# A change to a kernel

A Trainium2 kernel in Tile for eight cores. Each change is traced through the code before it is run; then its result is given, and at the end why.

## The inputs

From the reference program:

~~~python
kernel_name = 'mk_rec_standalone_d1_rec_r8_3a41ec'
~~~

The reference program's inputs, by name, type and shape, before any split over the cores:

~~~text
r_x: bfloat16 [512, 32, 128]
r_noise: bfloat16 [512, 32, 8]
L0_rec_ln1_w: bfloat16 [128]
L0_rec_ln1_b: bfloat16 [128]
L0_rec_ln2_w: bfloat16 [128]
L0_rec_ln2_b: bfloat16 [128]
L0_rec_Wq: bfloat16 [4, 128, 32]
L0_rec_Wk: bfloat16 [4, 128, 32]
L0_rec_Wv: bfloat16 [4, 128, 32]
L0_rec_Wo: bfloat16 [128, 128]
L0_rec_bo: bfloat16 [128]
L0_rec_Wr: bfloat16 [128, 8]
L0_rec_br: bfloat16 [8]
L0_rec_Wn: bfloat16 [128, 8]
L0_rec_bn: bfloat16 [8]
L0_rec_Wsk: bfloat16 [128, 1]
L0_rec_bsk: bfloat16 [1]
L0_rec_W1: bfloat16 [8, 128, 512]
L0_rec_b1: bfloat16 [8, 512]
L0_rec_W2: bfloat16 [8, 512, 128]
L0_rec_b2: bfloat16 [8, 128]
~~~

## The kernel

This version passes the check below. Lines that stand in the diff are not repeated here, as marked.

~~~python
# ... lines 1 to 5 stand in the diff
AX = mybir.AxisListType
BF, FP = dt.bfloat16, dt.float32
# ... lines 8 to 16 stand in the diff
def input_shard_spec():
    return {"r_x": (SH, None, None), "r_noise": (SH, None, None)}
def kernel(tc, ins, outs):
    nc = tc.nc
    L = lambda n: ins["L0_rec_" + n][:]
    with tc.tile_pool(name="const", bufs=1) as cp, \
         tc.tile_pool(name="work", bufs=2) as wp, \
         tc.tile_pool(name="psA", bufs=1, space=bass.MemoryType.PSUM) as psA, \
         tc.tile_pool(name="psB", bufs=4, space=bass.MemoryType.PSUM) as psB:
# ... lines 26 to 69 stand in the diff
        nc.gpsimd.memset(epst[:], EPS)
        ones = cp.tile([128, 128], BF, name="ones")
        nc.gpsimd.memset(ones[:], 1.0)
        ident = cp.tile([128, 128], BF, name="ident")
        nc.gpsimd.affine_select(out=ident[:], in_=ones[:], pattern=[[-1, 128]], compare_op=A.is_equal, fill=0.0, base=0, channel_multiplier=1)
        zer = cp.tile([128, 128], BF, name="zer")
        nc.gpsimd.memset(zer[:], 0.0)
        mask = cp.tile([128, 4, 32], BF, name="mask")
        for b in range(4):
            nc.gpsimd.affine_select(out=mask[b * 32:(b + 1) * 32], in_=zer[b * 32:(b + 1) * 32].rearrange("p (j k) -> p j k", j=4),
                                    pattern=[[0, 4], [-1, 32]], compare_op=A.is_ge, fill=-1e30, base=0, channel_multiplier=1)
        on16 = cp.tile([128, 128], H16, name="on16")
        nc.gpsimd.memset(on16[:], 1.0)
# ... lines 83 to 96 stand in the diff
        nc.vector.tensor_scalar(out=pr_i[:, 0:1], in0=pidx[:], scalar1=15, scalar2=None, op0=A.bitwise_and)
        nc.vector.tensor_scalar(out=pr_i[:, 1:2], in0=pidx[:], scalar1=4, scalar2=None, op0=A.logical_shift_right)
        pr_f = cp.tile([128, 2], FP, name="pr_f")
        nc.vector.tensor_copy(pr_f[:], pr_i[:])
        rep16 = cp.tile([128, 8, 16], H16, name="rep16")
        nc.vector.tensor_scalar(out=rep16[:], in0=ior[:].unsqueeze(1).broadcast_to([128, 8, 16]), scalar1=pr_f[:, 0:1], scalar2=None, op0=A.is_equal)
        bmask = cp.tile([128, 8], H16, name="bmask")
        nc.vector.tensor_scalar(out=bmask[:], in0=ior[:, 0:8], scalar1=pr_f[:, 1:2], scalar2=None, op0=A.is_equal)
        Mall = cp.tile([128, NW, 5, 8], BF, name="Mall")
        nc.gpsimd.memset(Mall[:], 0.0)
        Rall = cp.tile([128, NW, 5, 8], FP, name="Rall")
        x1all = cp.tile([128, NW, 4, 128], FP, name="x1all")
        nxall = cp.tile([128, NW, 512], BF, name="nxall")
# ... lines 110 to 117 stand in the diff
                nc.vector.bn_stats(out=st[:, i], in_=src[:, i])
            for i in range(4):
                nc.vector.bn_aggr(out=mv[:, i], in_=st[:, i])
            rs = wp.tile([128, 4], FP, name="rs")
# ... lines 122 to 128 stand in the diff
                nc.tensor.transpose(out=p[:, i * 128:(i + 1) * 128], in_=src[:, i], identity=ident[:])
            o = out.rearrange("c (q i) -> c i q", i=4) if perm else out.rearrange("c (i q) -> c i q", i=4)
# ... lines 131 to 139 stand in the diff
                nc.tensor.matmul(p[:], lhsT=t[:].rearrange("c h s -> c (h s)"), rhs=hT[:], start=True, stop=True)
                s = wp.tile([128, 512], BF, name=n)
# ... lines 142 to 196 stand in the diff
                nc.tensor.matmul(pr[:, i, 0:17], lhsT=nxT[:, i * 128:(i + 1) * 128], rhs=Wr[:], start=False, stop=True, skip_group_check=True)
            rt = wp.tile([128, 4, 17], FP, name="rt")
            nc.vector.tensor_copy(rt[:], pr[:, :, 0:17])
            t1 = wp.tile([128, 4, 8], FP, name="t1")
            nc.scalar.activation(t1[:], rt[:, :, 8:16], F.Abs)
            nc.scalar.activation(t1[:], t1[:], F.Exp, scale=-1.0)
            nc.scalar.activation(t1[:], t1[:], F.Ln, bias=1.0)
            ny = wp.tile([128, 4, 8], FP, name="ny")
# ... lines 205 to 210 stand in the diff
            nc.vector.tensor_reduce(out=m1[:], in_=ny[:], axis=AX.X, op=A.max)
            E = eall[:, w]
            nc.vector.tensor_tensor(out=E[:, 0], in0=ny[:], in1=bc(m1), op=A.is_ge)
            nk = wp.tile([128, 4, 8], FP, name="nk")
            nc.vector.scalar_tensor_tensor(out=nk[:], in0=E[:, 0], scalar=-1e30, in1=ny[:], op0=A.mult, op1=A.add)
            nc.vector.tensor_reduce(out=m2[:], in_=nk[:], axis=AX.X, op=A.max)
            nc.vector.tensor_tensor(out=E[:, 1], in0=nk[:], in1=bc(m2), op=A.is_ge)
            ns = wp.tile([128, 4], FP, name="ns")
            nc.vector.tensor_scalar(out=ns[:], in0=rt[:, :, 16], scalar1=0.0, scalar2=None, op0=A.is_le)
            g = wp.tile([128, 2, 4], FP, name="g")
            d = wp.tile([128, 4], FP, name="d")
            nc.vector.tensor_tensor(out=d[:], in0=m2[:], in1=m1[:], op=A.subtract)
            nc.scalar.activation(d[:], d[:], F.Exp)
            s1 = wp.tile([128, 4], FP, name="s1")
            nc.vector.tensor_scalar(out=s1[:], in0=d[:], scalar1=1.0, scalar2=None, op0=A.add)
            nc.vector.reciprocal(s1[:], s1[:])
            nc.vector.tensor_tensor(out=g[:, 0], in0=ns[:], in1=s1[:], op=A.mult)
            nc.vector.tensor_tensor(out=g[:, 1], in0=g[:, 0], in1=d[:], op=A.mult)
# ... lines 229 to 234 stand in the diff
            for i in range(4):
                nc.tensor.matmul(pkv[:, i + 1:5], lhsT=ones[:], rhs=Mall[:, w, i:i + 1].broadcast_to([128, 4 - i, 8]), start=False, stop=(i == 3), skip_group_check=True)
# ... lines 237 to 313 stand in the diff
            nc.vector.tensor_tensor(out=G[:], in0=eall[:, w, 0], in1=gov[:, w, 0].unsqueeze(2).broadcast_to([128, 4, 8]), op=A.mult)
            nc.vector.tensor_tensor(out=t2[:], in0=eall[:, w, 1], in1=gov[:, w, 1].unsqueeze(2).broadcast_to([128, 4, 8]), op=A.mult)
            nc.vector.tensor_tensor(out=G[:], in0=G[:], in1=t2[:], op=A.add)
            for e in range(8):
# ... lines 318 to 324 stand in the diff
                        nc.scalar.activation(hh[:, k], p[:], F.Relu, bias=b1f[:, e, k:k + 1])
                py = fb[2 + e % 2][:].rearrange("p (i c) -> p i c", i=4)
                for i in range(4):
                    nc.tensor.matmul(py[:, i], lhsT=ones[0:1, :], rhs=b2r[:, e * 128:(e + 1) * 128], start=True, stop=False, skip_group_check=True)
                    for k in range(4):
# ... lines 330 to 343 stand in the diff
        nc.vector.tensor_copy(flgi[:], flg[:])
        rv = nc.values_load(flgi[0:1, 0:1])
        fb = [psB.tile([128, 512], FP, name="mmp") for _ in range(4)]
        fb += [cp.tile([128, 4, 512], BF, name="fbh"), cp.tile([128, 4, 8], FP, name="fbG"), cp.tile([128, 4, 8], FP, name="fbt")]
# ... lines 348 to 361 stand in the diff
~~~

## The check

Each version is built for the chip and then run in the instruction-level simulator with its race detector on. The run must end, and the outputs must be finite and agree with the reference within bounds. A version can fail by a data race, a semaphore race, a deadlock, NaN or inf, wrong values, a read of memory that it has not written, or a refusal by the build. The simulator fills memory that was never written with NaN and refuses most reads of bytes that still belong to an earlier tile. Tile gives a tile its slot at its first write; tiles of one tag take their slots in the order in which the code first writes them, while other ready work may be reordered; a deadlock over slots is found when the kernel is built. The race detector takes semaphore waits and drains, with what follows from them, as order. Queue order serves between TensorE's matmuls and transposes, except in the row-tile case below; on another engine it does not order a compute instruction's write after an earlier compute instruction's read, whatever the distance. It also counts as data races, when nothing orders them, two engines on one PSUM bank and 32-partition quadrant, reads included; two matmuls from different row tiles of one tiling mode into one bank and quadrant; and two Pool instructions in which different Q7 cores both read or both write the same 16 partitions, the cores being counted from each operand's start partition. A wait on an engine's compute instruction covers its earlier compute instructions. Most reads of SBUF or PSUM bytes last written under another tensor's name are refused, padding included.

## Change 1, to the kernel above

~~~diff
--- before.py
+++ after.py
@@ -1,5 +1,4 @@
 from concourse import mybir, bass
-from concourse.kernels.custom_comms.mesh import tile_mesh_allgather_device
 dt = mybir.dt
 A = mybir.AluOpType
 F = mybir.ActivationFunctionType
@@ -8,9 +7,10 @@
 SH = ("core_a", "core_b", "hbm")
 NW = 4
 EPS = 1e-5
-CAP = 96
+CAP = 192
 NS = 8 * CAP
 NQ = NS // 16
+CQ = CAP // 16
 HC = NS // 2
 H16, I32, U16 = dt.float16, dt.int32, dt.uint16
 SCALE = 128.0 ** -0.5
@@ -26,44 +26,55 @@
         nc.scalar.preload_act_table_set("natural_log_exp_and_others")
         x = cp.tile([128, NW, 4, 128], BF, name="x")
         xs = ins["r_x"].rearrange("b t c -> (b t) c").rearrange("(w p i) c -> p w i c", w=NW, p=128)
-        for w in range(NW):
-            nc.sync.dma_start(out=x[:, w], in_=xs[:, w])
         Wq = cp.tile([128, 4, 32], BF, name="Wq")
         Wk = cp.tile([128, 4, 32], BF, name="Wk")
         Wv = cp.tile([128, 4, 32], BF, name="Wv")
-        for t, n in ((Wq, "Wq"), (Wk, "Wk"), (Wv, "Wv")):
-            nc.scalar.dma_start(out=t[:], in_=L(n).rearrange("h c s -> c h s"))
         vec = cp.tile([128, 4], BF, name="vec")
-        for j, n in enumerate(("ln1_w", "ln1_b", "ln2_w", "ln2_b")):
-            nc.scalar.dma_start(out=vec[:, j:j + 1], in_=L(n).rearrange("(c o) -> c o", o=1))
         Wo = cp.tile([128, 128], BF, name="Wo")
-        nc.scalar.dma_start(out=Wo[:], in_=L("Wo"))
         Wr = cp.tile([128, 17], BF, name="Wr")
-        nc.scalar.dma_start(out=Wr[:, 0:8], in_=L("Wr"))
-        nc.scalar.dma_start(out=Wr[:, 8:16], in_=L("Wn"))
-        nc.scalar.dma_start(out=Wr[:, 16:17], in_=L("Wsk"))
         rows = cp.tile([1, 128 + 17], BF, name="rows")
-        row = lambda n: L(n).rearrange("(o c) -> o c", o=1)
-        nc.scalar.dma_start(out=rows[:, 0:128], in_=row("bo"))
-        nc.scalar.dma_start(out=rows[:, 128:136], in_=row("br"))
-        nc.scalar.dma_start(out=rows[:, 136:144], in_=row("bn"))
-        nc.scalar.dma_start(out=rows[:, 144:145], in_=row("bsk"))
         noi = cp.tile([128, NW, 4, 8], BF, name="noi")
-        nc.sync.dma_start(out=noi[:], in_=ins["r_noise"].rearrange("b t e -> (b t) e").rearrange("(w p i) e -> p w i e", w=NW, p=128))
         W1 = cp.tile([128, 8, 512], BF, name="W1")
         W2 = cp.tile([128, 8, 4, 128], BF, name="W2")
-        nc.sync.dma_start(out=W1[:], in_=L("W1").rearrange("e c f -> c e f"))
-        nc.sync.dma_start(out=W2[:], in_=L("W2").rearrange("e (k p) c -> p e k c", p=128))
         b1 = cp.tile([128, 8, 4], BF, name="b1")
+        b2 = cp.tile([128, 8], BF, name="b2")
         b2r = cp.tile([1, 8 * 128], BF, name="b2r")
-        nc.sync.dma_start(out=b1[:], in_=L("b1").rearrange("e (k p) -> p e k", p=128), allow_slow_non_contiguous=True)
-        nc.sync.dma_start(out=b2r[:], in_=L("b2").rearrange("(o e) c -> o (e c)", o=1))
-        b2 = cp.tile([128, 8], BF, name="b2")
-        nc.sync.dma_start(out=b2[:], in_=L("b2").rearrange("e c -> c e"), allow_slow_non_contiguous=True)
+        row = lambda n: L(n).rearrange("(o c) -> o c", o=1)
+        col = lambda n: L(n).rearrange("(c o) -> c o", o=1)
+        sp = lambda o, i: nc.sync.dma_start(out=o, in_=i, allow_slow_non_contiguous=True)
+        po = lambda o, i: nc.gpsimd.dma_start(out=o, in_=i, allow_slow_non_contiguous=True)
+        sp(x[:, 0], xs[:, 0])
+        sp(Wq[:], L("Wq").rearrange("h c s -> c h s"))
+        sp(vec[:, 0:1], col("ln1_w"))
+        sp(vec[:, 1:2], col("ln1_b"))
+        sp(Wk[:], L("Wk").rearrange("h c s -> c h s"))
+        sp(Wv[:], L("Wv").rearrange("h c s -> c h s"))
+        sp(x[:, 1], xs[:, 1])
+        sp(Wo[:], L("Wo"))
+        sp(rows[:, 0:128], row("bo"))
+        sp(vec[:, 2:3], col("ln2_w"))
+        sp(vec[:, 3:4], col("ln2_b"))
+        sp(Wr[:, 0:8], L("Wr"))
+        sp(Wr[:, 8:16], L("Wn"))
+        sp(Wr[:, 16:17], L("Wsk"))
+        sp(rows[:, 128:136], row("br"))
+        sp(rows[:, 136:144], row("bn"))
+        sp(rows[:, 144:145], row("bsk"))
+        sp(noi[:], ins["r_noise"].rearrange("b t e -> (b t) e").rearrange("(w p i) e -> p w i e", w=NW, p=128))
+        sp(b1[:], L("b1").rearrange("e (p k) -> p e k", k=4))
+        sp(b2[:], L("b2").rearrange("e c -> c e"))
+        sp(x[:, 2], xs[:, 2])
+        for h in range(2):
+            sp(W1[:, h * 4:h * 4 + 4], L("W1")[h * 4:h * 4 + 4].rearrange("e c f -> c e f"))
+        for h in range(2):
+            sp(W2[:, h * 4:h * 4 + 4], L("W2")[h * 4:h * 4 + 4].rearrange("e (p k) c -> p e k c", k=4))
+        sp(x[:, 3], xs[:, 3])
+        sp(b2r[:], L("b2").rearrange("(o e) c -> o (e c)", o=1))
         b2f = cp.tile([128, 8], FP, name="b2f")
         nc.vector.tensor_copy(b2f[:], b2[:])
         vecf = cp.tile([128, 4], FP, name="vecf")
-        nc.vector.tensor_copy(vecf[:], vec[:])
+        nc.vector.tensor_copy(vecf[:, 0:2], vec[:, 0:2])
+        nc.vector.tensor_copy(vecf[:, 2:4], vec[:, 2:4])
         b1f = cp.tile([128, 8, 4], FP, name="b1f")
         nc.vector.tensor_copy(b1f[:], b1[:])
         epst = cp.tile([128, 1], FP, name="epst")
@@ -83,14 +94,12 @@
         id16 = ident
         tri = cp.tile([128, 128], BF, name="tri")
         nc.gpsimd.affine_select(out=tri[:], in_=ones[:], pattern=[[1, 128]], compare_op=A.is_gt, fill=0.0, base=0, channel_multiplier=-1)
-        ioq = cp.tile([128, NS // 16], H16, name="ioq")
-        nc.gpsimd.iota(ioq[:], [[1, NS // 16]], base=1, channel_multiplier=0, allow_small_or_imprecise_dtypes=True)
         ior = cp.tile([128, 16], H16, name="ior")
         nc.gpsimd.iota(ior[:], [[1, 16]], base=0, channel_multiplier=0, allow_small_or_imprecise_dtypes=True)
         tokc = cp.tile([128, 2, 4], H16, name="tokc")
         nc.gpsimd.iota(tokc[:], [[0, 2], [128, 4]], base=0, channel_multiplier=1, allow_small_or_imprecise_dtypes=True)
         ebase = cp.tile([128, 8], FP, name="ebase")
-        nc.gpsimd.iota(ebase[:], [[CAP, 8]], base=16, channel_multiplier=0, allow_small_or_imprecise_dtypes=True)
+        nc.gpsimd.iota(ebase[:], [[256, 8]], base=0, channel_multiplier=0, allow_small_or_imprecise_dtypes=True)
         pidx = cp.tile([128, 1], I32, name="pidx")
         nc.gpsimd.iota(pidx[:], [[0, 1]], base=0, channel_multiplier=1)
         pr_i = cp.tile([128, 2], I32, name="pr_i")
@@ -110,8 +119,10 @@
         gall = cp.tile([128, NW, 2, 4], FP, name="gall")
         gov = cp.tile([128, NW, 2, 4], FP, name="gov")
         eall = cp.tile([128, NW, 2, 4, 8], FP, name="eall")
-        mine = cp.tile([128, NW * 512], BF, name="mine")
-        def layernorm(src, dst):
+        mine = [cp.tile([128, 4, 128], BF, name="mine%d" % w) for w in range(NW)]
+        ev = [cp.tile([128, 8, 512], BF, name="ev%d" % w) for w in range(NW)]
+        of = outs[0].rearrange("b t c -> (b t) c").rearrange("(r w p i) c -> w p r (i c)", r=8, w=NW, p=128)
+        def layernorm(src, dst, eng):
             st = wp.tile([128, 4, 6], FP, name="st")
             mv = wp.tile([128, 4, 2], FP, name="mv")
             for i in range(4):
@@ -122,7 +133,7 @@
             nc.scalar.activation(rs[:], mv[:, :, 1], F.Ln, bias=epst[:])
             nc.scalar.activation(rs[:], rs[:], F.Exp, scale=-0.5)
             for i in range(4):
-                nc.vector.tensor_scalar(out=dst[:, i], in0=src[:, i], scalar1=mv[:, i, 0:1], scalar2=rs[:, i:i + 1], op0=A.subtract, op1=A.mult)
+                eng.tensor_scalar(out=dst[:, i], in0=src[:, i], scalar1=mv[:, i, 0:1], scalar2=rs[:, i:i + 1], op0=A.subtract, op1=A.mult)
         def transp(src, out, wcol, bcol, perm):
             p = psB.tile([128, 1024], BF, name="mmp")
             for i in range(4):
@@ -131,9 +142,11 @@
             nc.scalar.activation(o, p[:, 0:512].rearrange("c (i q) -> c i q", i=4), F.Identity, bias=vecf[:, bcol:bcol + 1], scale=vecf[:, wcol:wcol + 1])
         def pre(w):
             ln = wp.tile([128, 4, 128], BF, name="ln")
-            layernorm(x[:, w], ln)
+            layernorm(x[:, w], ln, nc.gpsimd if w else nc.vector)
+            yield
             hT = wp.tile([128, 512], BF, name="hT")
             transp(ln, hT[:], 0, 1, True)
+            yield
             qk = []
             for t, n in ((Wq, "qT"), (Wk, "kT")):
                 p = psB.tile([128, 512], FP, name="mmp")
@@ -142,55 +155,69 @@
                 nc.scalar.activation(s[:], p[:], F.Copy)
                 qk.append(s)
             qT, kT = qk
+            yield
             pv = psB.tile([128, 512], FP, name="mmp")[:].rearrange("p (i c) -> p i c", i=4)
             for j in range(4):
                 nc.tensor.matmul(pv[:, j], lhsT=hT[:, j * 128:(j + 1) * 128], rhs=Wv[:].rearrange("c h s -> c (h s)"), start=True, stop=True)
             v = wp.tile([128, 4, 128], BF, name="v")
             nc.scalar.activation(v[:], pv, F.Copy)
-            sc = psA.tile([128, 4, 512], FP, name="att")
-            for h in range(4):
-                nc.tensor.matmul(sc[:, h, 0:128], lhsT=ident[:], rhs=mask[:].rearrange("p j k -> p (j k)"), start=True, stop=False, skip_group_check=True)
-            for j in range(4):
+            yield
+            sc = psA.tile([128, 2, 512], FP, name="att")
+            for hp in range(2):
+              for h in range(2):
+                nc.tensor.matmul(sc[:, h, hp * 128:hp * 128 + 128], lhsT=ident[:], rhs=mask[:].rearrange("p j k -> p (j k)"), start=True, stop=False, skip_group_check=True)
+              for j in range(4):
                 for b in range(4):
-                    for h in range(4):
+                    for h in (hp * 2, hp * 2 + 1):
                         c = j * 128 + b * 32
-                        nc.tensor.matmul(sc[b * 32:(b + 1) * 32, h, j * 32:(j + 1) * 32], lhsT=qT[h * 32:(h + 1) * 32, c:c + 32],
+                        nc.tensor.matmul(sc[b * 32:(b + 1) * 32, h % 2, hp * 128 + j * 32:hp * 128 + (j + 1) * 32], lhsT=qT[h * 32:(h + 1) * 32, c:c + 32],
                                          rhs=kT[h * 32:(h + 1) * 32, c:c + 32], start=False, stop=True, skip_group_check=True, tile_position=(h * 32, b * 32))
-            scv = sc[:, :, 0:128].rearrange("p h (j k) -> p h j k", j=4)
-            mx = wp.tile([128, 4, 4], FP, name="mx")
+            yield
+            scv = sc[:, :, 0:256].rearrange("p h (j k) -> p h j k", j=8)
+            mx = wp.tile([128, 2, 8], FP, name="mx")
             nc.vector.tensor_reduce(out=mx[:], in_=scv, axis=AX.X, op=A.max)
-            dlt = wp.tile([128, 4, 4, 32], FP, name="dlt")
-            nc.vector.tensor_tensor(out=dlt[:], in0=scv, in1=mx[:].unsqueeze(3).broadcast_to([128, 4, 4, 32]), op=A.subtract)
-            pe = wp.tile([128, 4, 4, 32], BF, name="pe")
+            yield
+            dlt = wp.tile([128, 2, 8, 32], FP, name="dlt")
+            nc.vector.tensor_tensor(out=dlt[:], in0=scv, in1=mx[:].unsqueeze(3).broadcast_to([128, 2, 8, 32]), op=A.subtract)
+            pe = wp.tile([128, 2, 8, 32], BF, name="pe")
             nc.scalar.activation(pe[:], dlt[:], F.Exp, scale=SCALE)
-            sm = wp.tile([128, 4, 4], FP, name="sm")
+            yield
+            sm = wp.tile([128, 2, 8], FP, name="sm")
             nc.vector.tensor_reduce(out=sm[:], in_=pe[:], axis=AX.X, op=A.add)
-            rc = wp.tile([128, 4, 4], BF, name="rc")
+            rc = wp.tile([128, 2, 8], BF, name="rc")
             with nc.allow_low_precision("softmax normaliser"):
                 nc.vector.reciprocal(rc[:], sm[:])
-            pn = wp.tile([128, 4, 4, 32], BF, name="pn")
-            nc.gpsimd.tensor_tensor(out=pn[:], in0=pe[:], in1=rc[:].unsqueeze(3).broadcast_to([128, 4, 4, 32]), op=A.mult)
-            pT = wp.tile([128, 4, 4, 32], BF, name="pT")
+            pn = wp.tile([128, 2, 8, 32], BF, name="pn")
+            nc.gpsimd.tensor_tensor(out=pn[:], in0=pe[:], in1=rc[:].unsqueeze(3).broadcast_to([128, 2, 8, 32]), op=A.mult)
+            pT = wp.tile([128, 2, 8, 32], BF, name="pT")
             nc.vector.transpose(out=pT[:].rearrange("p h j q -> p (h j q)"), in_=pn[:].rearrange("p h j q -> p (h j q)"))
-            av = psA.tile([128, 4, 512], FP, name="att")
-            for j in range(4):
-                for h in range(4):
-                    for b in range(4):
-                        nc.tensor.matmul(av[h * 32:(h + 1) * 32, b, j * 32:(j + 1) * 32], lhsT=v[b * 32:(b + 1) * 32, j, h * 32:(h + 1) * 32],
-                                         rhs=pT[b * 32:(b + 1) * 32, h, j], start=True, stop=True, skip_group_check=True, tile_position=(b * 32, h * 32))
+            yield
+            av = psA.tile([128, 2, 512], FP, name="att")
+            px = psB.tile([128, 512], FP, name="mmp")[:].rearrange("p (i c) -> p i c", i=4)
+            for bp in range(2):
+                for j in range(4):
+                    for h in range(4):
+                        for b in (bp * 2, bp * 2 + 1):
+                            nc.tensor.matmul(av[h * 32:(h + 1) * 32, b % 2, bp * 128 + j * 32:bp * 128 + (j + 1) * 32], lhsT=v[b * 32:(b + 1) * 32, j, h * 32:(h + 1) * 32],
+                                             rhs=pT[b * 32:(b + 1) * 32, h % 2, h // 2 * 4 + j], start=True, stop=True, skip_group_check=True, tile_position=(b * 32, h * 32))
+                if bp == 0:
+                    nc.tensor.matmul(px, lhsT=ident[:], rhs=x[:, w], start=True, stop=False, skip_group_check=True)
+            yield
             aT = wp.tile([128, 512], BF, name="aT")
-            nc.scalar.activation(aT[:].rearrange("c (j b q) -> c b j q", j=4, b=4), av[:, :, 0:128].rearrange("c b (j q) -> c b j q", j=4), F.Copy)
-            px = psB.tile([128, 512], FP, name="mmp")[:].rearrange("p (i c) -> p i c", i=4)
-            nc.tensor.matmul(px, lhsT=ident[:], rhs=x[:, w], start=True, stop=False, skip_group_check=True)
+            for bp in range(2):
+                nc.scalar.activation(aT[:].rearrange("c (j a b q) -> c a b j q", j=4, a=2, b=2)[:, bp], av[:, :, bp * 128:bp * 128 + 128].rearrange("c b (j q) -> c b j q", j=4), F.Copy)
             for i in range(4):
                 nc.tensor.matmul(px[:, i], lhsT=ones[0:1, :], rhs=rows[:, 0:128], start=False, stop=False, skip_group_check=True)
                 nc.tensor.matmul(px[:, i], lhsT=aT[:].rearrange("c (q i) -> c i q", i=4)[:, i], rhs=Wo[:], start=False, stop=True, skip_group_check=True)
+            yield
             x1 = x1all[:, w]
             nc.scalar.activation(x1, px, F.Copy)
             ln2 = wp.tile([128, 4, 128], BF, name="ln")
-            layernorm(x1, ln2)
+            layernorm(x1, ln2, nc.vector)
+            yield
             nxT = nxall[:, w]
             transp(ln2, nxT, 2, 3, False)
+            yield
             pr = psB.tile([128, 512], FP, name="mmp")[:].rearrange("p (i c) -> p i c", i=4)
             for i in range(4):
                 nc.tensor.matmul(pr[:, i, 0:17], lhsT=ones[0:1, :], rhs=rows[:, 128:145], start=True, stop=False, skip_group_check=True)
@@ -205,6 +232,7 @@
             nc.vector.scalar_tensor_tensor(out=ny[:], in0=rt[:, :, 8:16], scalar=0.0, in1=t1[:], op0=A.max, op1=A.add)
             nc.vector.tensor_tensor(out=ny[:], in0=ny[:], in1=noi[:, w], op=A.mult)
             nc.vector.tensor_tensor(out=ny[:], in0=ny[:], in1=rt[:, :, 0:8], op=A.add)
+            yield
             m1 = wp.tile([128, 4], FP, name="m1")
             m2 = wp.tile([128, 4], FP, name="m2")
             bc = lambda t: t[:].unsqueeze(2).broadcast_to([128, 4, 8])
@@ -229,6 +257,7 @@
             En = wp.tile([128, 2, 4, 8], FP, name="En")
             nc.vector.tensor_tensor(out=En[:], in0=E, in1=ns[:].unsqueeze(1).unsqueeze(3).broadcast_to([128, 2, 4, 8]), op=A.mult)
             nc.vector.tensor_tensor(out=Mall[:, w, 0:4], in0=En[:, 0], in1=En[:, 1], op=A.add)
+            yield
             pk = psB.tile([128, 512], FP, name="mmp")
             pkv = pk[:, 0:40].rearrange("p (i e) -> p i e", i=5)
             nc.tensor.matmul(pkv, lhsT=tri[:], rhs=Mall[:, w], start=True, stop=False, skip_group_check=True)
@@ -237,77 +266,85 @@
             R = Rall[:, w]
             nc.vector.tensor_copy(R, pkv)
             T = wp.tile([128, 4, 8], FP, name="T")
-            nc.vector.tensor_tensor(out=T[:], in0=R[:, 0:4], in1=ebase[:].unsqueeze(1).broadcast_to([128, 4, 8]), op=A.add)
-            nc.vector.scalar_tensor_tensor(out=T[:], in0=R[:, 0:4], scalar=float(CAP), in1=T[:], op0=A.is_lt, op1=A.mult)
-            nc.vector.tensor_tensor(out=En[:], in0=En[:], in1=T[:].unsqueeze(1).broadcast_to([128, 2, 4, 8]), op=A.mult)
-            sl = wp.tile([128, 2, 4], FP, name="sl")
-            nc.vector.tensor_reduce(out=sl[:], in_=En[:], axis=AX.X, op=A.add)
-            nc.vector.scalar_tensor_tensor(out=gall[:, w], in0=sl[:], scalar=0.0, in1=g[:], op0=A.is_gt, op1=A.mult)
+            nc.vector.scalar_tensor_tensor(out=T[:], in0=R[:, 0:4], scalar=255.0, in1=ebase[:].unsqueeze(1).broadcast_to([128, 4, 8]), op0=A.min, op1=A.add)
+            Ev = wp.tile([128, 2, 4, 8], FP, name="Ev")
+            nc.vector.tensor_tensor(out=Ev[:], in0=E, in1=T[:].unsqueeze(1).broadcast_to([128, 2, 4, 8]), op=A.mult)
+            si = wp.tile([128, 2, 4], I32, name="si")
+            with nc.allow_low_precision("integers below 2048"):
+                nc.vector.tensor_reduce(out=si[:], in_=Ev[:], axis=AX.X, op=A.add)
+            yield
+            qi = wp.tile([128, 3, 2, 4], I32, name="qi")
+            nc.vector.tensor_scalar(out=qi[:, 0], in0=si[:], scalar1=4, scalar2=15, op0=A.logical_shift_right, op1=A.bitwise_and)
+            nc.vector.tensor_scalar(out=qi[:, 1], in0=si[:], scalar1=15, scalar2=None, op0=A.bitwise_and)
+            nc.vector.tensor_scalar(out=qi[:, 2], in0=si[:], scalar1=8, scalar2=None, op0=A.logical_shift_right)
+            qf = wp.tile([128, 2, 2, 4], H16, name="qf")
+            nc.vector.tensor_copy(qf[:], qi[:, 0:2])
+            Or = wp.tile([128, 2, 4, 16], H16, name="Or")
+            O12 = wp.tile([128, 2, 4, CQ], H16, name="O12")
+            shp = [128, 2, 4, CQ]
+            nc.vector.tensor_tensor(out=O12[:], in0=ior[:, 0:CQ].unsqueeze(1).unsqueeze(1).broadcast_to(shp), in1=qf[:, 0].unsqueeze(3).broadcast_to(shp), op=A.is_equal)
+            Oq = wp.tile([128, 8, 8, CQ], H16, name="Oq")
+            shp = [128, 8, 8, CQ]
+            nc.gpsimd.tensor_tensor(out=Oq[:], in0=O12[:].rearrange("p k i q -> p (k i) q").unsqueeze(2).broadcast_to(shp),
+                                    in1=En[:].rearrange("p k i e -> p (k i) e").unsqueeze(3).broadcast_to(shp), op=A.mult)
+            shp = [128, 2, 4, 16]
+            nc.vector.tensor_tensor(out=Or[:], in0=ior[:].unsqueeze(1).unsqueeze(1).broadcast_to(shp), in1=qf[:, 1].unsqueeze(3).broadcast_to(shp), op=A.is_equal)
+            nc.vector.tensor_tensor(out=Or[:], in0=Or[:], in1=tokc[:].unsqueeze(3).broadcast_to(shp), op=A.mult)
+            slg = wp.tile([128, 2, 4], FP, name="slg")
+            nc.vector.scalar_tensor_tensor(out=slg[:], in0=qi[:, 2], scalar=float(CAP - 256), in1=si[:], op0=A.mult, op1=A.add)
+            sb = wp.tile([128, 2, 4, 8], H16, name="sb")
+            nc.vector.scalar_tensor_tensor(out=sb[:].rearrange("p k i g -> p (k i) g"), in0=slg[:].rearrange("p k i -> p (k i)").unsqueeze(2).broadcast_to([128, 8, 8]), scalar=float(NS - 1), in1=bmask[:].unsqueeze(1).broadcast_to([128, 8, 8]), op0=A.min, op1=A.mult)
+            nc.vector.scalar_tensor_tensor(out=gall[:, w], in0=qi[:, 0], scalar=float(CQ), in1=g[:], op0=A.is_lt, op1=A.mult)
             nc.vector.tensor_tensor(out=gov[:, w], in0=g[:], in1=gall[:, w], op=A.subtract)
-            si = wp.tile([128, 2, 4], I32, name="si")
-            nc.vector.tensor_copy(si[:], sl[:])
-            qi = wp.tile([128, 2, 4], I32, name="qi")
-            nc.vector.tensor_scalar(out=qi[:], in0=si[:], scalar1=4, scalar2=None, op0=A.logical_shift_right)
-            nc.vector.tensor_scalar(out=si[:], in0=si[:], scalar1=15, scalar2=None, op0=A.bitwise_and)
-            qf = wp.tile([128, 2, 4], H16, name="qf")
-            rf = wp.tile([128, 2, 4], H16, name="rf")
-            nc.vector.tensor_copy(qf[:], qi[:])
-            nc.vector.tensor_copy(rf[:], si[:])
-            Oq = wp.tile([128, 2, 4, NS // 16], H16, name="Oq")
-            shp = [128, 2, 4, NS // 16]
-            nc.vector.tensor_tensor(out=Oq[:], in0=ioq[:].unsqueeze(1).unsqueeze(1).broadcast_to(shp), in1=qf[:].unsqueeze(3).broadcast_to(shp), op=A.is_equal)
-            Or = wp.tile([128, 2, 4, 16], H16, name="Or")
-            shp = [128, 2, 4, 16]
-            nc.vector.tensor_tensor(out=Or[:], in0=ior[:].unsqueeze(1).unsqueeze(1).broadcast_to(shp), in1=rf[:].unsqueeze(3).broadcast_to(shp), op=A.is_equal)
-            Ow = wp.tile([128, 8, 8, 16], H16, name="Ow")
-            shp = [128, 8, 8, 16]
-            nc.vector.tensor_tensor(out=Ow[:], in0=Or[:].rearrange("p k i r -> p (k i) r").unsqueeze(2).broadcast_to(shp),
-                                    in1=tokc[:].rearrange("p k i -> p (k i)").unsqueeze(2).unsqueeze(3).broadcast_to(shp), op=A.mult)
-            slg = wp.tile([128, 2, 4], H16, name="slg")
-            nc.vector.tensor_scalar(out=slg[:], in0=sl[:], scalar1=-16.0, scalar2=0.0, op0=A.add, op1=A.max)
-            sb = wp.tile([128, 2, 4, 8], H16, name="sb")
-            nc.vector.tensor_tensor(out=sb[:], in0=slg[:].unsqueeze(3).broadcast_to([128, 2, 4, 8]), in1=bmask[:].unsqueeze(1).unsqueeze(1).broadcast_to([128, 2, 4, 8]), op=A.mult)
+            yield
             pi = psB.tile([128, 512], FP, name="mmp")
             rpl = rep16[:].rearrange("p a b -> p (a b)")
-            nc.tensor.matmul(pi[:, NQ:NQ + 64], lhsT=rpl, rhs=sb[:].rearrange("p k i g -> p (k i g)"), start=True, stop=True, skip_group_check=True)
             for k in range(2):
                 for i in range(4):
-                    nc.tensor.matmul(pi[:, 0:NS // 16], lhsT=Ow[:, k * 4 + i].rearrange("p a b -> p (a b)"), rhs=Oq[:, k, i], start=(k + i == 0), stop=(k + i == 4), skip_group_check=True)
+                    nc.tensor.matmul(pi[0:16, 256:256 + NQ], lhsT=Or[:, k, i], rhs=Oq[:, k * 4 + i].rearrange("p e q -> p (e q)"), start=(k + i == 0), stop=(k + i == 4), skip_group_check=True)
+            i16 = wp.tile([16, NQ], H16, name="i16")
+            nc.vector.tensor_copy(i16[:], pi[0:16, 256:256 + NQ])
+            nc.tensor.matmul(pi[:, 0:NQ], lhsT=rpl[0:16, :], rhs=i16[:], start=True, stop=True, skip_group_check=True)
+            nc.tensor.matmul(pi[:, NQ:NQ + 64], lhsT=rpl, rhs=sb[:].rearrange("p k i g -> p (k i g)"), start=True, stop=True, skip_group_check=True)
             ix = wp.tile([128, 176], U16, name="ix", bufs=4)
             nc.vector.memset(ix[:, NQ + 64:NQ + 80], 0)
             nc.vector.tensor_copy(ix[:, 0:NQ + 64], pi[:, 0:NQ + 64])
-            return ix
-        def ffn(w, ix):
+            ixs[w] = ix
+        def ffn(w):
+            ix = ixs[w]
             xg = wp.tile([128, 2, HC], BF, name="xg")
             for k in range(2):
                 nc.gpsimd.indirect_copy(xg[:, k].unsqueeze(2), nxall[:, w].unsqueeze(2), ix[:, k * HC // 16:(k + 1) * HC // 16], i_know_this_is_slow=True)
             y = wp.tile([128, NS], BF, name="y", bufs=4)
+            ys[w] = y
+            yield
             for e in range(8):
                 hh = wp.tile([128, 4, CAP], BF, name="hh")
                 for k in range(4):
                     if k % 2 == 0:
                         p = psB.tile([128, 512], FP, name="mmp")
                     ps = p[:, k % 2 * 256:k % 2 * 256 + CAP]
-                    nc.tensor.matmul(ps, lhsT=W1[:, e, k * 128:(k + 1) * 128], rhs=xg[:, e // 4, e % 4 * CAP:(e % 4 + 1) * CAP], start=True, stop=True, skip_group_check=True)
-                    if k % 2:
-                        nc.vector.tensor_scalar(out=hh[:, k], in0=ps, scalar1=b1f[:, e, k:k + 1], scalar2=0.0, op0=A.add, op1=A.max)
-                    else:
-                        nc.scalar.activation(hh[:, k], ps, F.Relu, bias=b1f[:, e, k:k + 1])
+                    nc.tensor.matmul(ps, lhsT=W1[:, e].rearrange("c (p k) -> c k p", k=4)[:, k], rhs=xg[:, e // 4, e % 4 * CAP:(e % 4 + 1) * CAP], start=True, stop=True, skip_group_check=True)
+                    nc.scalar.activation(hh[:, k], ps, F.Relu, bias=b1f[:, e, k:k + 1])
                 py = psB.tile([128, 512], FP, name="mmp")
                 for k in range(4):
                     nc.tensor.matmul(py[:, 0:CAP], lhsT=W2[:, e, k], rhs=hh[:, k], start=(k == 0), stop=(k == 3), skip_group_check=True)
-                nc.scalar.activation(y[:, e * CAP:(e + 1) * CAP], py[:, 0:CAP], F.Identity, bias=b2f[:, e:e + 1])
-            return y
-        def combine(w, ix, y):
+                nc.vector.tensor_scalar(out=y[:, e * CAP:(e + 1) * CAP], in0=py[:, 0:CAP], scalar1=b2f[:, e:e + 1], scalar2=None, op0=A.add)
+                yield
+        def combine(w):
+            ix, y = ixs[w], ys[w]
             yg = wp.tile([128, 2, 516], BF, name="yg")
-            ov = mine[:].rearrange("p (w i c) -> p w i c", w=NW, i=4)
             for k in range(2):
                 nc.gpsimd.indirect_copy(yg[:, k].unsqueeze(2), y[:].unsqueeze(2), ix[:, NQ + k * 32:NQ + k * 32 + 33], i_know_this_is_slow=True)
                 p = psB.tile([128, 1024], BF, name="mmp")
                 for i in range(4):
                     nc.tensor.transpose(out=p[:, i * 128:(i + 1) * 128], in_=yg[:, k, i * 128:(i + 1) * 128], identity=ident[:])
                 for i in range(4):
-                    nc.vector.scalar_tensor_tensor(out=(x1all[:, w, i] if k == 0 else ov[:, w, i]), in0=p[:, i * 128:(i + 1) * 128], scalar=gall[:, w, k, i:i + 1], in1=x1all[:, w, i], op0=A.mult, op1=A.add)
+                    nc.vector.scalar_tensor_tensor(out=(x1all[:, w, i] if k == 0 else mine[w][:, i]), in0=p[:, i * 128:(i + 1) * 128], scalar=gall[:, w, k, i:i + 1], in1=x1all[:, w, i], op0=A.mult, op1=A.add)
+            cc.remote_dma_broadcast_einops(ev[w][:], mine[w][:].rearrange("p i c -> p (i c)"), remote_sem=cc.sems[w], repeat="R p f -> S p R f")
+        def store(w):
+            cc.wait_inc(cc.sems[w], 16, acquire=[ev[w][:]])
+            nc.sync.dma_start(out=of[w], in_=ev[w][:])
         def dense(w, fb):
             G = fb[5]
             t2 = fb[6]
@@ -318,7 +355,7 @@
                 hh = fb[4]
                 for k in range(4):
                     p = fb[k % 2]
-                    nc.tensor.matmul(p[:], lhsT=W1[:, e, k * 128:(k + 1) * 128], rhs=nxall[:, w], start=True, stop=True)
+                    nc.tensor.matmul(p[:], lhsT=W1[:, e].rearrange("c (p k) -> c k p", k=4)[:, k], rhs=nxall[:, w], start=True, stop=True)
                     if k % 2:
                         nc.vector.tensor_scalar(out=hh[:, k], in0=p[:], scalar1=b1f[:, e, k:k + 1], scalar2=0.0, op0=A.add, op1=A.max)
                     else:
@@ -330,14 +367,34 @@
                         nc.tensor.matmul(py[:, i], lhsT=hh[:, k, i * 128:(i + 1) * 128], rhs=W2[:, e, k], start=False, stop=(k == 3), skip_group_check=True)
                 for i in range(4):
                     nc.vector.scalar_tensor_tensor(out=x1all[:, w, i], in0=py[:, i], scalar=G[:, i, e:e + 1], in1=x1all[:, w, i], op0=A.mult, op1=A.add)
-        ix = {}
-        y = {}
-        ix[0] = pre(0)
-        ix[1] = pre(1)
-        y[0] = ffn(0, ix[0])
-        ix[2] = pre(2)
-        y[1] = ffn(1, ix[1])
-        ix[3] = pre(3)
+        ixs, ys = {}, {}
+        cm = tc.collective(replica_groups=[list(range(8))], shared_outs=[e[:] for e in ev], sems=NW)
+        cc = cm.__enter__()
+        def run(active, stop=lambda: False, queue=()):
+            queue = list(queue)
+            while active and not stop():
+                for gkey in list(active):
+                    try:
+                        next(active[gkey])
+                    except StopIteration:
+                        del active[gkey]
+                        done.add(gkey)
+                for item in list(queue):
+                    need, key, mk = item
+                    if need(done):
+                        active[key] = mk()
+                        queue.remove(item)
+            return queue
+        done = set()
+        act = {"p0": pre(0)}
+        tick = [0]
+        q = [(lambda d: True, "p1", lambda: pre(1)),
+             (lambda d: "p0" in d, "p2", lambda: pre(2)), (lambda d: "p0" in d, "m0", lambda: ffn(0)),
+             (lambda d: "p1" in d, "p3", lambda: pre(3)), (lambda d: "p1" in d and "m0" in d, "m1", lambda: ffn(1)),
+             (lambda d: "p2" in d and "m1" in d, "m2", lambda: ffn(2))]
+        for _ in range(5):
+            next(act["p0"])
+        q = run(act, lambda: "p3" in done, q)
         flg = cp.tile([128, 1], FP, name="flg")
         flgi = cp.tile([128, 1], I32, name="flgi")
         nc.vector.tensor_reduce(out=flg[:], in_=Rall[:, :, 4], axis=AX.XY, op=A.max)
@@ -348,14 +405,15 @@
         with tc.If(rv > CAP):
             for w in range(NW):
                 dense(w, fb)
-        combine(0, ix[0], y[0])
-        y[2] = ffn(2, ix[2])
-        combine(1, ix[1], y[1])
-        y[3] = ffn(3, ix[3])
-        combine(2, ix[2], y[2])
-        combine(3, ix[3], y[3])
-        ev = cp.tile([128, 8, NW * 512], BF, name="ev")
-        tile_mesh_allgather_device(tc, ev[:], mine[:], "R p f -> S p R f", replica_groups=[list(range(8))])
-        of = outs[0].rearrange("b t c -> (b t) c").rearrange("(r w p i) c -> p r w (i c)", r=8, w=NW, p=128)
-        for r in range(8):
-            nc.sync.dma_start(out=of[:, r], in_=ev[:, r].rearrange("p (w f) -> p w f", w=NW))
+        if "m1" not in done and "m1" not in act:
+            act["m1"] = ffn(1)
+        combine(0)
+        run({"m1": act["m1"]} if "m1" in act else {})
+        for w in (2, 3):
+            combine(w - 1)
+            m = act.get("m%d" % w) or ffn(w)
+            run({"m": m})
+        combine(3)
+        for w in range(NW):
+            store(w)
+        cm.__exit__(None, None, None)
~~~

### Trace

**Step 1. The hunks in order.**
- Constants: CAP 192, so NS = 1536, NQ = 96, CQ = 12, HC = 768. The allgather import goes.
- - Loads: all on the sync queue, with W2 and b1 split as `(p k)`.
- `ioq` is gone and `ebase` becomes 256·e. `mine` and `ev` become four tiles each.
- `layernorm` takes an engine, which is GpSimd for w > 0.
- `pre` becomes a generator. `att` shrinks to two banks, with heads and b packed in pairs. `px` moves between the two `av` halves.
- Routing is rewritten: `si`, `qi`, `O12`, `Oq`, `Or`, `i16`, `slg`, `sb`.
- - `ffn` and `combine` take results from dictionaries. A collective is opened with four semaphores, and a driver `run` interleaves the generators.

**Step 2. Loads and weight layout.** Is the hidden index consistent? b1 uses f = 4p + k, W1 is read as `rearrange("c (p k) -> c k p", k=4)[:, k]`, and W2 is loaded `"e (p k) c -> p e k c"`. All three agree, and `dense` uses the same W1 view. `vecf` is written in halves 0:2 and 2:4, both before use. Every loaded tile keeps its writer, and `po` is never called.

**Step 3. Score matmuls.** `sc` holds two banks. For hp = 0, head 0 goes to bank 0 from row tile 0 and head 1 to bank 1 from row tile 32. For hp = 1, head 2 goes to bank 0 from row tile 64. Heads 0 and 2 thus meet in one bank and quadrant from different row tiles.

Does anything order them? Between the halves stand the mask matmuls with `lhsT=ident[:]`, a full 128-row tile into the same two banks. Queue order holds from head 0 to that matmul, and from it to head 2. All of them touch the same banks of one tensor, and head 2 accumulates onto the mask's columns.

Does the second mask's `start=True` hurt the first half? The Trainium skill says that it clears the bank's bits and not its data. Half 0 is already complete by then, and columns 128:256 have their bits set afresh. The accumulation is right.

**Step 4. The `av` matmuls.** For bp = 0, b = 0 and 1 go to banks 0 and 1. For bp = 1, b = 2 (row tile 64) goes to bank 0, in the same quadrants as b = 0. The Trainium skill's PSUM page says that software must synchronise different row tiles in one bank. Here the separator is `if bp == 0: nc.tensor.matmul(px, lhsT=ident[:], rhs=x[:, w], ...)`, again a full-array matmul, which gives order by queue if it stays between the halves.

Does it stay? `px` shares no tensor with `av` and does not need `pT`, so no data edge pins it. If it were issued before the first half, or held for an `mmp` slot until after the second, b = 0 and b = 2 would be unordered. In code order it lies between them, and priority follows code order.

On the slot side, `mmp` has four. In w = 0, `px` is preceded by the other generator's transpose tile, whose life is short. One `px` is held for two rounds (steps 9 to 11), leaving three slots, so a long delay is unlikely. A hoist while TensorE waits on `pT` remains possible. This is the open risk.

**Step 5. Softmax indices.** Column hp·128 + j·32 becomes index hp·4 + j in the `j=8` view. The V product reads `pT[..., h % 2, h // 2 * 4 + j]`, which matches. `aT` is viewed `(j a b q)` and filled at a = bp, so token order is j, b, q as before.

**Step 6. Routing by numbers.** T = min(R, 255) + 256e. Expert 3, rank 37 gives si = 805; qi0 = (805 >> 4) & 15 = 2, qi1 = 5, qi2 = 3. slg = 3·(−64) + 805 = 613 = 3·192 + 37, as required. Rank 200 gives qi0 = 12, matches none of 0..11, and `gall` is zero by `is_lt` with CQ; slg is capped at 1535, so the gather stays inside `y`. All 1536 columns of `y` are written, so zero times them is finite. Skipped tokens have En = 0 and g = 0. fp16 holds integers to 2048 exactly.

**Step 7. The index PSUM tile.** The matmuls fill `pi[0:16, 256:352]` with `start` at k + i = 0 and `stop` at 4. `i16` then copies it, and `rpl[0:16, :]` spreads row r to every partition with p & 15 = r. Slot e·192 + 16q + r sits in column 12e + q, as the gather reads it. Later `start=True` matmuls clear only bits of a finished group. K = 16 and K = 128 are different tiling modes, so queue order is enough. `ix` is 176 wide: 160 copied and 16 set to zero; the gather with k = 1 ends at 96 + 65 = 161.

**Step 8. The driver, run by hand.** `pre` ends on its 17th next, `ffn` on its 10th. p0 has five before the loop and ends in round 12. p1 runs rounds 2 to 18, p2 13 to 29, p3 19 to 35, m0 13 to 22, m1 23 to 32. m2 starts in round 33 and has three steps when p3 stops the loop. m1 is done, so `run({})` does nothing. w = 2 resumes m2; w = 3 makes a fresh `ffn(3)`. Every `ixs` and `ys` exists before `combine` uses it.

**Step 9. Slots.** At most two `pre` generators are alive, against `bufs=2`. `att` has one slot: p0's `av` ends in round 5 and p1's `sc` begins in round 6; p2's ends in 22 and p3's begins in 23. p1's `av` ends in round 11, before p2's `sc` in 17. No cycle. PSUM uses 2 + 4 banks.

**Step 10. Engines.** GpSimd touches only SBUF, `ln`, `pn` and `Oq` among it. Its operands start at partition 0, so cores keep to their own partitions. The two `ps` halves of one bank are read by ScalarE while TensorE writes the other, which Tile serialises within a tensor.

**Step 11. Collective.** Each `mine[w]` is written once and sent once, each `ev[w]` has its own semaphore, and `cc.wait_inc(cc.sems[w], 16, acquire=[ev[w][:]])` precedes its store. Whether 16 is the sum of eight senders' increments is set by the unseen helper; the Trainium skill does not say. `dense` runs before every `combine`, so its additions reach `mine`.

**Step 12. Weighing.** Index arithmetic, layouts and slots all close. The riskiest access is `av` with row tiles 0 and 64 in bank 0; the `px` matmul under `if bp == 0` closes it so long as issue follows code order there. If it moves, the outcome is a data race. The hand interleaving points to a schedule close to code order, so the forecast is a pass, with that race as the main alternative.

Verdict before the run: it passes the check (chance of passing: 62 in 100).

### Result

The version failed with a data race.

~~~text
concourse.bass_interp.WorkerRaceCondition: Worker process crashed during simulation: 1 (exit code 1), 2 (exit code 1), 3 (exit code 1), 4 (exit code 1), 5 (exit code 1), 6 (exit code 1), 7 (exit code 1), 8 (exit code 1)
Worker 1 raised bass_rust.PsumBankConflict: PSUM bank conflict (core 0): PE WRITE(att_256) and the earlier PE WRITE(att_256) both use PSUM bank 0, partitions 0-31, and nothing orders them: the earlier instruction is PE instruction #80 and engine PE is only synchronized with PE instructions through #16. PSUM collision: two Tensor Engine matmuls from different row tiles (stationary operands at SBUF partitions 0 and 64, tiling mode 32x32) write the same PSUM bank quadrant (partitions 0-31 and 0-31) without ordering. The PE array runs different row tiles of one tiling mode concurrently; on trn2 th [cut]
Prior Instruction I-283 :  PE Matmult out=[dt.float32@att_256_set+96:[[1024, 32], [1, 32]]] in=[dt.bfloat16@kT_247_set+384:[[512, 32], [1, 32]], dt.bfloat16@qT_243_set+384:[[512, 32], [1, 32]]] start_tensor_calc=False stop_tensor_calc=True tile_size=(32, 32) tile_position=(0, 0) ldweights=False  layer=timed_kernel
Current Instruction I-293 :  PE Matmult out=[dt.float32@att_256_set+128:[[1024, 32], [1, 32]]] in=[dt.bfloat16@kT_247_set+32768:[[512, 32], [1, 32]], dt.bfloat16@qT_243_set+32768:[[512, 32], [1, 32]]] start_tensor_calc=False stop_tensor_calc=True tile_size=(32, 32) tile_position=(64, 0) ldweights=False  layer=timed_kernel
Prior Instruction Traceback:
File "kernel.py", line 396, in kernel
next(act["p0"])
File "kernel.py", line 173, in pre
nc.tensor.matmul(sc[b * 32:(b + 1) * 32, h % 2, hp * 128 + j * 32:hp * 128 + (j + 1) * 32], lhsT=qT[h * 32:(h + 1) * 32, c:c + 32],
~~~

## Trying a fix

The detector stops at two score matmuls into `att_256`, bank 0, partitions 0-31. The earlier, PE #80 (I-283), has tile position (0, 0) and column 96: head 0, j = 3, b = 0. The current, I-293, has (64, 0) and column 128: head 2, j = 0. PE is only synchronized through #16. Step 3 saw this pair but took the mask matmul in between for order; queue order does not serve across row tiles of one tiling mode in one bank and quadrant. The packing by `h % 2` set it off. A repair can supply a wait, an explicit drain or separate banks. Four row tiles reach every quadrant, so four banks per tile need no wait, and 4 + 4 banks fit PSUM. The `av` halves, packed by `b % 2` around `px`, carry the same slip and get the same cure.

~~~diff
--- before.py
+++ after.py
@@ -163,35 +163,35 @@
             nc.scalar.activation(v[:], pv, F.Copy)
             yield
-            sc = psA.tile([128, 2, 512], FP, name="att")
+            sc = psA.tile([128, 4, 512], FP, name="att")
             for hp in range(2):
-              for h in range(2):
-                nc.tensor.matmul(sc[:, h, hp * 128:hp * 128 + 128], lhsT=ident[:], rhs=mask[:].rearrange("p j k -> p (j k)"), start=True, stop=False, skip_group_check=True)
+              for h in (hp * 2, hp * 2 + 1):
+                nc.tensor.matmul(sc[:, h, 0:128], lhsT=ident[:], rhs=mask[:].rearrange("p j k -> p (j k)"), start=True, stop=False, skip_group_check=True)
               for j in range(4):
                 for b in range(4):
                     for h in (hp * 2, hp * 2 + 1):
                         c = j * 128 + b * 32
-                        nc.tensor.matmul(sc[b * 32:(b + 1) * 32, h % 2, hp * 128 + j * 32:hp * 128 + (j + 1) * 32], lhsT=qT[h * 32:(h + 1) * 32, c:c + 32],
+                        nc.tensor.matmul(sc[b * 32:(b + 1) * 32, h, j * 32:(j + 1) * 32], lhsT=qT[h * 32:(h + 1) * 32, c:c + 32],
                                          rhs=kT[h * 32:(h + 1) * 32, c:c + 32], start=False, stop=True, skip_group_check=True, tile_position=(h * 32, b * 32))
             yield
-            scv = sc[:, :, 0:256].rearrange("p h (j k) -> p h j k", j=8)
-            mx = wp.tile([128, 2, 8], FP, name="mx")
+            scv = sc[:, :, 0:128].rearrange("p h (j k) -> p h j k", j=4)
+            mx = wp.tile([128, 4, 4], FP, name="mx")
             nc.vector.tensor_reduce(out=mx[:], in_=scv, axis=AX.X, op=A.max)
             yield
-            dlt = wp.tile([128, 2, 8, 32], FP, name="dlt")
-            nc.vector.tensor_tensor(out=dlt[:], in0=scv, in1=mx[:].unsqueeze(3).broadcast_to([128, 2, 8, 32]), op=A.subtract)
-            pe = wp.tile([128, 2, 8, 32], BF, name="pe")
+            dlt = wp.tile([128, 4, 4, 32], FP, name="dlt")
+            nc.vector.tensor_tensor(out=dlt[:], in0=scv, in1=mx[:].unsqueeze(3).broadcast_to([128, 4, 4, 32]), op=A.subtract)
+            pe = wp.tile([128, 4, 4, 32], BF, name="pe")
             nc.scalar.activation(pe[:], dlt[:], F.Exp, scale=SCALE)
             yield
-            sm = wp.tile([128, 2, 8], FP, name="sm")
+            sm = wp.tile([128, 4, 4], FP, name="sm")
             nc.vector.tensor_reduce(out=sm[:], in_=pe[:], axis=AX.X, op=A.add)
-            rc = wp.tile([128, 2, 8], BF, name="rc")
+            rc = wp.tile([128, 4, 4], BF, name="rc")
             with nc.allow_low_precision("softmax normaliser"):
                 nc.vector.reciprocal(rc[:], sm[:])
-            pn = wp.tile([128, 2, 8, 32], BF, name="pn")
-            nc.gpsimd.tensor_tensor(out=pn[:], in0=pe[:], in1=rc[:].unsqueeze(3).broadcast_to([128, 2, 8, 32]), op=A.mult)
-            pT = wp.tile([128, 2, 8, 32], BF, name="pT")
+            pn = wp.tile([128, 4, 4, 32], BF, name="pn")
+            nc.gpsimd.tensor_tensor(out=pn[:], in0=pe[:], in1=rc[:].unsqueeze(3).broadcast_to([128, 4, 4, 32]), op=A.mult)
+            pT = wp.tile([128, 4, 4, 32], BF, name="pT")
             nc.vector.transpose(out=pT[:].rearrange("p h j q -> p (h j q)"), in_=pn[:].rearrange("p h j q -> p (h j q)"))
             yield
-            av = psA.tile([128, 2, 512], FP, name="att")
+            av = psA.tile([128, 4, 512], FP, name="att")
             px = psB.tile([128, 512], FP, name="mmp")[:].rearrange("p (i c) -> p i c", i=4)
             for bp in range(2):
@@ -199,6 +199,6 @@
                     for h in range(4):
                         for b in (bp * 2, bp * 2 + 1):
-                            nc.tensor.matmul(av[h * 32:(h + 1) * 32, b % 2, bp * 128 + j * 32:bp * 128 + (j + 1) * 32], lhsT=v[b * 32:(b + 1) * 32, j, h * 32:(h + 1) * 32],
-                                             rhs=pT[b * 32:(b + 1) * 32, h % 2, h // 2 * 4 + j], start=True, stop=True, skip_group_check=True, tile_position=(b * 32, h * 32))
+                            nc.tensor.matmul(av[h * 32:(h + 1) * 32, b, j * 32:(j + 1) * 32], lhsT=v[b * 32:(b + 1) * 32, j, h * 32:(h + 1) * 32],
+                                             rhs=pT[b * 32:(b + 1) * 32, h, j], start=True, stop=True, skip_group_check=True, tile_position=(b * 32, h * 32))
                 if bp == 0:
                     nc.tensor.matmul(px, lhsT=ident[:], rhs=x[:, w], start=True, stop=False, skip_group_check=True)
@@ -206,5 +206,5 @@
             aT = wp.tile([128, 512], BF, name="aT")
             for bp in range(2):
-                nc.scalar.activation(aT[:].rearrange("c (j a b q) -> c a b j q", j=4, a=2, b=2)[:, bp], av[:, :, bp * 128:bp * 128 + 128].rearrange("c b (j q) -> c b j q", j=4), F.Copy)
+                nc.scalar.activation(aT[:].rearrange("c (j a b q) -> c a b j q", j=4, a=2, b=2)[:, bp], av[:, bp * 2:bp * 2 + 2, 0:128].rearrange("c b (j q) -> c b j q", j=4), F.Copy)
             for i in range(4):
                 nc.tensor.matmul(px[:, i], lhsT=ones[0:1, :], rhs=rows[:, 0:128], start=False, stop=False, skip_group_check=True)
~~~

Bank h now sees only row tile 32h for the scores, and bank b only row tile 32b for `av`, so no pair like the reported one is left. The softmax shapes return to [4, 4]; the copies to `aT` take banks 2bp and 2bp + 1. PSUM fills all eight banks, as in the passing kernel. No tile or wait is added. The remaining risk is a fault in the routing, driver or collective that the early stop hid. Chance of passing: 77 in 100.

The patched version passed the check.

The run confirms that with `sc` and `av` indexed by `h` and `b` the check passes; the patched version was not run on a chip. The patch cures the fault, since no bank takes two row tiles from one `att` tile's products. The two-bank packing of `att`, which is part of the change, is given up; the halves and the place of `px` stay. The `av` hunk was not run alone, so its need is not proven by a run.

## Why change 1 failed

The deciding rule is in the check and on the Trainium skill's PSUM page: queue order serves between TensorE writes except across row tiles of one tiling mode in one bank and quadrant, where software must synchronise. The mask matmuls are queue entries and not waits.

Before the change the scores went to bank `h` and the `av` products to bank `b`, so each bank met one row tile of the 32x32 mode.

Chip: unclear. The PSUM page records errors or wrong sums for different row tiles of one mode in one bank and quadrant. Whether a full-array matmul between them separates them on silicon is left open here.

The trace in hindsight. Step 3 went wrong. It found the right pair of heads, then closed it with "Queue order holds from head 0 to that matmul, and from it to head 2." It assumed that two queue-order links through a full-array matmul make an order between row tiles. The printed lines `h % 2` and `tile_position=(h * 32, b * 32)`, with the check's exception for row tiles, were enough to see this.

Step 4 saw the same hazard in `av` (b = 0 and b = 2 in bank 0), but tied it to `px` being moved. By the same rule `px` would not order them even in place, and it does not write `att`. No run reached that second pair; the patched version lacks it. Step 12 repeats the claim that the `px` matmul closes this access while issue follows code order, so its forecast rests on the same error.

Step 11 left the count 16 open: eight pushing senders at 2 each give it.

Two smaller slips decided nothing. Step 1 gives `layernorm` to GpSimd for w > 0, but that holds only for the first call in `pre`; the second passes `nc.vector`. Step 10's "Its operands start at partition 0" holds for the three tiles it lists and not for the unchanged `affine_select` calls on `mask`, which start at `b * 32`.

To carry over. When PSUM is packed tighter, list for each bank and 32-partition quadrant the row tiles that write it. If two row tiles of one tiling mode meet there, look for a semaphore wait or drain between them, and do not accept another matmul in the queue as that order.
